# Attention phase: cost model that spreads the row-max chunks over the TensorE steps, and the ones-row setup on GpSimd

A Trainium2 kernel in raw Bass, reviewed for correctness before it was run.

## The reference

~~~python
import numpy as np
import jax
import jax.numpy as jnp
def _softmax(x, axis=-1):
    return jax.nn.softmax(x, axis=axis)
def _gelu(x):
    return jax.nn.gelu(x, approximate=True)
def _silu(x):
    return jax.nn.silu(x)
def _sigmoid(x):
    return jax.nn.sigmoid(x)
def _layernorm(x, axis=-1, eps=1e-05):
    m = jnp.mean(x, axis=axis, keepdims=True)
    v = jnp.var(x, axis=axis, keepdims=True)
    return (x - m) / jnp.sqrt(v + eps)
def _scatter_add(tgt, idx, src, axis=0):
    return tgt.at[idx].add(src)
def _segment_sum(src, seg, n):
    return jax.ops.segment_sum(src, seg, n)
kernel_name = 'mk_prb_d1_jaxref_r2_cb913a'
def setup_inputs(seed: int=0):
    np.random.seed(seed)
    _w = jnp.asarray
    def _L0_attn_setup():
        import jax, jax.numpy as jnp
        import numpy as np
        D_EMB = 512
        D_ATTN = 512
        NUM_HEADS = 16
        HEAD_DIM = D_ATTN // NUM_HEADS
        SEQ = 1024
        BS = 2
        key = jax.random.key(seed)
        ks = jax.random.split(key, 6)
        s = 1.0 / np.sqrt(D_EMB)
        return {'x': jax.random.normal(ks[0], (BS, SEQ, D_EMB), dtype=jnp.float32), 'W_q': jax.random.uniform(ks[1], (D_ATTN, D_EMB), jnp.float32, -s, s), 'W_k': jax.random.uniform(ks[2], (D_ATTN, D_EMB), jnp.float32, -s, s), 'W_v': jax.random.uniform(ks[3], (D_ATTN, D_EMB), jnp.float32, -s, s), 'W_o': jax.random.uniform(ks[4], (D_ATTN, D_ATTN), jnp.float32, -s, s), 'b_o': jax.random.uniform(ks[5], (D_ATTN,), jnp.float32, -s, s)}
    _L0_attn_in = _L0_attn_setup()
    def _L0_ffn_setup():
        import jax, jax.numpy as jnp
        import numpy as np
        DIM = 512
        def _reference_tuple_inner(x, W_r, W_k, W_v, mu_r, mu_k):
            B, T, C = x.shape
            x_prev = jnp.concatenate([jnp.zeros((B, 1, C), x.dtype), x[:, :-1, :]], axis=1)
            xr = mu_r * x + (1.0 - mu_r) * x_prev
            xk = mu_k * x + (1.0 - mu_k) * x_prev
            r = jax.nn.sigmoid(jnp.einsum('btc,dc->btd', xr, W_r))
            k = jnp.einsum('btc,dc->btd', xk, W_k)
            k_act = jnp.square(jax.nn.relu(k))
            out = r * jnp.einsum('btc,dc->btd', k_act, W_v)
            new_state = x[:, -1, :]
            return (out, new_state)
        key = jax.random.key(seed)
        ks = jax.random.split(key, 6)
        B, T, C = (8, 1024, DIM)
        x = jax.random.normal(ks[0], (B, T, C), dtype=jnp.float32)
        s = 1.0 / np.sqrt(C)
        W_r = jax.random.uniform(ks[1], (C, C), jnp.float32, -s, s)
        W_k = jax.random.uniform(ks[2], (C, C), jnp.float32, -s, s)
        W_v = jax.random.uniform(ks[3], (C, C), jnp.float32, -s, s)
        mu_r = jax.random.uniform(ks[4], (C,), jnp.float32)
        mu_k = jax.random.uniform(ks[5], (C,), jnp.float32)
        return {'x': x, 'W_r': W_r, 'W_k': W_k, 'W_v': W_v, 'mu_r': mu_r, 'mu_k': mu_k}
    _L0_ffn_in = _L0_ffn_setup()
    _d = {'L0_attn_x': _L0_attn_in['x'], 'L0_attn_W_q': _L0_attn_in['W_q'], 'L0_attn_W_k': _L0_attn_in['W_k'], 'L0_attn_W_v': _L0_attn_in['W_v'], 'L0_attn_W_o': _L0_attn_in['W_o'], 'L0_attn_b_o': _L0_attn_in['b_o'], 'L0_ffn_W_r': _L0_ffn_in['W_r'], 'L0_ffn_W_k': _L0_ffn_in['W_k'], 'L0_ffn_W_v': _L0_ffn_in['W_v'], 'L0_ffn_mu_r': _L0_ffn_in['mu_r'], 'L0_ffn_mu_k': _L0_ffn_in['mu_k']}
    _x0 = _d['L0_attn_x']
    _d['L0_attn_x'] = jax.random.normal(jax.random.fold_in(jax.random.key(seed), 1), (4, 2048, 512), dtype=_x0.dtype)
    del _x0
    return _d
def reference(L0_attn_x, L0_attn_W_q, L0_attn_W_k, L0_attn_W_v, L0_attn_W_o, L0_attn_b_o, L0_ffn_W_r, L0_ffn_W_k, L0_ffn_W_v, L0_ffn_mu_r, L0_ffn_mu_k):
    def _L0_attn_ref(x, W_q, W_k, W_v, W_o, b_o):
        import jax, jax.numpy as jnp
        import numpy as np
        D_EMB = 512
        D_ATTN = 512
        NUM_HEADS = 16
        HEAD_DIM = D_ATTN // NUM_HEADS
        SEQ = 1024
        BS = 2
        bs, seq_len, _ = x.shape
        q = jnp.einsum('bse,ae->bsa', x, W_q).reshape(bs, seq_len, NUM_HEADS, HEAD_DIM)
        k = jnp.einsum('bse,ae->bsa', x, W_k).reshape(bs, seq_len, NUM_HEADS, HEAD_DIM)
        v = jnp.einsum('bse,ae->bsa', x, W_v).reshape(bs, seq_len, NUM_HEADS, HEAD_DIM)
        q = q.transpose(0, 2, 1, 3)
        k = k.transpose(0, 2, 1, 3)
        v = v.transpose(0, 2, 1, 3)
        scores = jnp.einsum('bhqd,bhkd->bhqk', q, k)
        causal = jnp.tril(jnp.ones((seq_len, seq_len), dtype=bool))
        scores = jnp.where(causal, scores, -jnp.inf)
        attn = jax.nn.softmax(scores / np.sqrt(HEAD_DIM), axis=-1)
        ctx = jnp.einsum('bhqk,bhkd->bhqd', attn, v)
        ctx = ctx.transpose(0, 2, 1, 3).reshape(bs, seq_len, D_ATTN)
        return jnp.einsum('bsa,oa->bso', ctx, W_o) + b_o
    def _L0_ffn_ref(x, W_r, W_k, W_v, mu_r, mu_k):
        import jax, jax.numpy as jnp
        import numpy as np
        DIM = 512
        def _reference_tuple_inner(x, W_r, W_k, W_v, mu_r, mu_k):
            B, T, C = x.shape
            x_prev = jnp.concatenate([jnp.zeros((B, 1, C), x.dtype), x[:, :-1, :]], axis=1)
            xr = mu_r * x + (1.0 - mu_r) * x_prev
            xk = mu_k * x + (1.0 - mu_k) * x_prev
            r = jax.nn.sigmoid(jnp.einsum('btc,dc->btd', xr, W_r))
            k = jnp.einsum('btc,dc->btd', xk, W_k)
            k_act = jnp.square(jax.nn.relu(k))
            out = r * jnp.einsum('btc,dc->btd', k_act, W_v)
            new_state = x[:, -1, :]
            return (out, new_state)
        return _reference_tuple_inner(x, W_r, W_k, W_v, mu_r, mu_k)[0]
    x = L0_attn_x
    xn = _layernorm(x, axis=-1)
    x = x + _L0_attn_ref(xn, L0_attn_W_q, L0_attn_W_k, L0_attn_W_v, L0_attn_W_o, L0_attn_b_o) + _L0_ffn_ref(xn, L0_ffn_W_r, L0_ffn_W_k, L0_ffn_W_v, L0_ffn_mu_r, L0_ffn_mu_k)
    return x
_drawn_inputs = setup_inputs
def setup_inputs(seed=0):
    import zlib
    import numpy as np
    out = dict(_drawn_inputs(seed))
    spreads = {}
    factors = {'L0_attn_W_q': 6.755, 'L0_attn_W_k': 6.449, 'L0_ffn_W_r': 3.158, 'L0_ffn_mu_r': 6.455}
    for name, (base, spread) in spreads.items():
        noise = np.random.default_rng([zlib.crc32(name.encode()), seed]).standard_normal(out[name].shape)
        drawn = base * np.exp(spread * noise) if base else spread * noise
        out[name] = jnp.asarray(drawn.astype(out[name].dtype))
    for name, factor in factors.items():
        out[name] = (out[name] * factor).astype(out[name].dtype)
    return out
~~~

## The kernel before

This version passed the check below.

Parts that the change does not touch are left out, as marked.

~~~python
from contextlib import ExitStack
import concourse.bass as bass
from concourse import mybir
F32 = mybir.dt.float32
F32R = mybir.dt.float32r
BF16 = mybir.dt.bfloat16
ALU = mybir.AluOpType
ACT = mybir.ActivationFunctionType
AX_X = mybir.AxisListType.X
P = 128
B, T, D = 4, 2048, 512
H, HD = 16, 32
HG = P // HD
G = H // HG
BLK = 512
NB = T // BLK
ET = D // P
TT = BLK // P
QK_ROWS = 3 * HD
SCALE = float(HD) ** -0.5
EPS = 1e-5
MASKED = -1e30
FIRST = 1
DMA_FIRST = 16
# ... lines 25 to 29 left out
def project_and_ffn(nc, x, w_t, b_o, mu_r, mu_k, q_hi, q_lo, k_hi, k_lo, v_all, part):
    NT = 2 * G + 4 * TT
    RING = 6
    Q0, K0, V0, R0, C0, F0 = 0, G, 2 * G, 2 * G + TT, 2 * G + 2 * TT, 2 * G + 3 * TT
    NS = 4
    with ExitStack() as ctx:
        def sb(name, shape, dt=F32):
            return ctx.enter_context(nc.sbuf_tensor(name, shape, dt))
        def sem(name):
            return ctx.enter_context(nc.semaphore(name))
# ... lines 40 to 63 left out
        ring = [ctx.enter_context(nc.psum_tensor(f"ring{s}", [P, BLK], F32)) for s in range(RING)]
        tps = [ctx.enter_context(nc.psum_tensor(f"tps{s}", [P, BLK], F32)) for s in range(2)]
# ... lines 66 to 103 left out
        LAST_READER = [(qk_done, Q0, 2 * G), (v_done, V0, TT), (tanh_done, R0, TT), (relu_done, C0, TT),
                       (f_done, F0, TT)]
        def wait_ring(eng, n0, m):
            i, blk = n0
            prev = blk * NT + m - RING
            for done, first, count in LAST_READER:
                if prev < 0:
                    eng.wait_ge(done, i * (NB * count) + FIRST)
                elif first <= prev % NT < first + count:
                    eng.wait_ge(done, i * (NB * count) + prev // NT * count + prev % NT - first + 1 + FIRST)
        with nc.Block() as block:
            @block.sync
            def _(sp):
# ... lines 117 to 128 left out
                with sp.Fori(0, B) as i:
                    for blk in range(NB):
                        for m in range(2 * G):
                            c = blk * 2 * G + m
                            g = m % G
                            hi, lo = (q_hi, q_lo) if m < K0 else (k_hi, k_lo)
                            rows = bass.ds(i * (G * P) + g * P, P)
                            sp.wait_ge(qk_done, i * (NB * 2 * G) + c + 1 + FIRST)
# ... lines 137 to 151 left out
                        nxt = blk + 2
                        row = i * T + nxt * BLK if nxt < NB else ((i + 1) % B) * T + (nxt - NB) * BLK
                        sp.dma_start(xb[blk % 2][:], x[bass.ds(row, BLK), :].rearrange("(t p) d -> p t d", p=P)
                                     ).then_inc(x_ld[blk % 2], 16)
# ... lines 156 to 162 left out
            @block.gpsimd
            def _(pool):
                nc.gpsimd.memset(ident[:], 1.0).then_inc(ones_set, 1)
                pool.wait_ge(ones_set, 1)
                nc.gpsimd.affine_select(out=ident[:], in_=ident[:], compare_op=ALU.is_equal, fill=0.0, base=0,
                                        pattern=[[-1, P]], channel_multiplier=1).then_inc(ident_set, 1)
                pool.wait_ge(small_ld, 48)
                def residual(buf, n):
                    pool.wait_ge(xn_done, n)
                    for t in range(TT):
                        nc.gpsimd.tensor_tensor(buf[:, t, :], buf[:, t, :], bias[:], ALU.add).then_inc(res_done, 1)
                residual(xb[0], TT)
                with pool.Fori(0, B) as i:
                    for blk in range(NB):
                        n = i * NB + blk
                        residual(xb[(blk + 1) % 2], (n + 2) * TT)
                        for t in range(TT):
                            c = blk * TT + t
                            pool.wait_ge(f_done, i * (NB * TT) + c + 1 + FIRST)
                            pool.wait_ge(res_done, (n + 1) * TT)
                            nc.gpsimd.tensor_tensor(f_out[c % 2][:], f_out[c % 2][:], xb[blk % 2][:, t, :],
                                                    ALU.add).then_inc(part_done, 1)
            @block.scalar
            def _(act):
# ... lines 187 to 208 left out
                with act.Fori(0, B) as i:
                    for blk in range(NB):
# ... lines 211 to 239 left out
                        for t in range(TT):
                            act.wait_ge(tile_done, tile0 + C0 + t + 1)
                            if t >= 2:
                                act.wait_ge(clo_done, n * TT + t - 1 + FIRST)
                            else:
                                act.wait_ge(clo_done, n * TT + FIRST)
                            nc.scalar.activation(relu[t % 2][:], ring[(blk * NT + C0 + t) % RING][:], ACT.Relu)\
# ... lines 247 to 252 left out
            def _(dve):
# ... lines 254 to 287 left out
                with dve.Fori(0, B) as i:
                    for blk in range(NB):
# ... lines 290 to 322 left out
                        if blk < NB - 1:
                            nc.vector.tensor_copy(xf[:, :, 0:1], xf[:, :, BLK:BLK + 1]).then_inc(col_zero, 1)
                        else:
                            nc.vector.memset(xf[:, :, 0:1], 0.0).then_inc(col_zero, 1)
                        s = (blk + 1) % 2
                        moments(xb[s], s, i * 32 + (16 if s else 32) + 16 * ((blk - (1 - s)) // 2 if s else (blk - 1) // 2), n + 1)
                        split_tile(6)
                        split_tile(7)
# ... lines 331 to 361 left out
                            dve.wait_ge(part_stored[c % 2], i * (NB * TT // 2 * 16) + 16 * (c // 2) + DMA_FIRST)
                            nc.vector.tensor_tensor(f_out[c % 2][:], ring[(blk * NT + F0 + t) % RING][:],
                                                    gate[:, t, :], ALU.mult).then_inc(f_done, 1)
            @block.tensor
            def _(pe):
                def transposes(n, first=False):
                    pe.wait_ge(xn_done, (n + 1) * TT)
                    for e in range(ET):
                        if e >= 2:
                            pe.wait_ge(xf_done, n * ET + e - 1)
                        elif e == 0 and not first:
                            pe.wait_ge(xf_done, n * ET)
                        for t in range(TT):
                            last = nc.tensor.transpose(tps[e % 2][:, t * P:(t + 1) * P], xn[:, t, e * P:(e + 1) * P],
                                                       ident[:])
                        last.then_inc(t_done, 1)
                def product(n0, m, pairs, operand=None):
                    wait_ring(pe, n0, m)
                    out = ring[(n0[1] * NT + m) % RING]
                    for k, (lhs, rhs) in enumerate(pairs):
                        if operand and k % 3 == 0:
                            pe.wait_ge(operand[0], operand[1] + k // 3 + 1)
                        last = nc.tensor.matmul(out[:], lhs, rhs, start=(k == 0), stop=(k == len(pairs) - 1))
                    last.then_inc(tile_done, 1)
                def channels_out(a, w, cols):
                    return [(wx[:, e, cols], ax[:, e, :]) for e in range(ET)
                            for wx, ax in ((w_hi[w], a[0]), (w_hi[w], a[1]), (w_lo[w], a[0]))]
                def tokens_out(a, w, cols):
                    return [(ax[:, e, cols], wx[:, e, :]) for e in range(ET)
                            for ax, wx in ((a[0], w_hi[w]), (a[0], w_lo[w]), (a[1], w_hi[w]))]
                a, b = (a_hi, a_lo), (b_hi, b_lo)
                tile = [slice(t * P, (t + 1) * P) for t in range(4)]
                pe.wait_ge(ident_set, 1)
                transposes(0, first=True)
                pe.wait_ge(w_split, 6)
                with pe.Fori(0, B) as i:
                    for blk in range(NB):
                        n = i * NB + blk
                        n0 = (i, blk)
                        for g in range(G):
                            product(n0, Q0 + g, channels_out(a, 0, tile[g]), (xlo_done, n * ET) if g == 0 else None)
                        for g in range(G):
                            product(n0, K0 + g, channels_out(a, 1, tile[g]))
                        for t in range(TT):
                            product(n0, V0 + t, tokens_out(a, 2, tile[t]))
                        pe.wait_ge(mlo_done, n * 2 + 1 + FIRST)
                        for t in range(TT):
                            product(n0, R0 + t, tokens_out(b, 3, tile[t]))
                        pe.wait_ge(mlo_done, n * 2 + 2 + FIRST)
                        for t in range(TT):
                            product(n0, C0 + t, channels_out(a, 4, tile[t]))
                        transposes(n + 1)
                        for t in range(TT):
                            product(n0, F0 + t, tokens_out(b, 5, tile[t]),
                                    (clo_done, n * TT + FIRST) if t == 0 else None)
def attention(nc, q_hi, q_lo, k_hi, k_lo, v_all, ctx_t):
    NG = B * G
    KT = T // P
    STEPS = [TT * (j + 1) for j in range(NB)]
    S0 = [sum(STEPS[:j]) for j in range(NB)]
    NSTEP = sum(STEPS)
    NPAIR = NSTEP // 2
    NPR = 4
    NX = 3
    ENTRY = []
    for j in range(NB):
        chunks = [(j, h, r, c) for h in range(HG) for r in range(TT) for c in range(j + 1)]
        ENTRY += chunks[:2 * NX] + ([(j - 1,)] if j else []) + chunks[2 * NX:]
    ENTRY.append((NB - 1,))
    NENT = len(ENTRY)
    TAKEN = [sum(len(x) > 1 for x in ENTRY[:e + 1]) for e in range(NENT)]
    NTAKE = TAKEN[-1]
    AHEAD = 76
    ROWS_AHEAD = sum(len(x) == 1 for x in ENTRY[:AHEAD])
    def share_out():
        pieces = []
        for n in range(NSTEP):
            j = max(j for j in range(NB) if S0[j] <= n)
            r = n - S0[j] - j * TT
            w = BLK - max(r, 0) * P
            qk = max(w, 2 * P) + (P if r >= 0 else 0)
            pieces += [qk, qk, 4 * w, qk, qk, 4 * w if n % 2 else 0]
        cost = [0 if len(x) == 1 else 140 + (BLK if x[3] < x[0] else (x[2] + 1) * P)
                for x in ENTRY[AHEAD:] + ENTRY[:AHEAD]]
        out, done, spent = [], 0, 0
        for x in pieces:
            spent += x
            until = done
            while until < NENT and sum(cost[:until + 1]) * sum(pieces) <= spent * sum(cost):
                until += 1
            out.append((AHEAD + done, AHEAD + until))
            done = until
        out[-1] = (out[-1][0], AHEAD + NENT)
        return out
    SHARE = share_out()
    NPIECE = len(SHARE) // NSTEP
    def step(x):
        over, n = divmod(x, NSTEP)
        j = max(j for j in range(NB) if S0[j] <= n)
        return over, j, n - S0[j], n
    def unit_ended(x, last):
        over, j, kt, n = step(x)
        return over * NB + j if x >= 0 and kt == STEPS[j] - 1 and not (last and over == 2) else None
    PEEL = 6
    NPAIRS = NG // 2
    PAIR = 2 * NSTEP
    def entries_of(x, last):
        over, j, kt, n = step(x)
        pieces = [[(over + p // NENT, p % NENT) for p in range(*SHARE[n * NPIECE + k])] for k in range(NPIECE)]
        return [[x for x in piece if not (last and x[0] >= 2)] for piece in pieces]
    def bank(place, period):
        return place % period % NX
    def bank_before(place, period):
        at = place % period
        return place - NX if at >= NX else place - at - 1 - (period - 1 - at) % NX
    with ExitStack() as ctx:
        def sb(name, shape, dt=F32):
            return ctx.enter_context(nc.sbuf_tensor(name, shape, dt))
        def sem(name):
            return ctx.enter_context(nc.semaphore(name))
        qs = [sb(f"q_stack{s}", [P, HG, T], F32R) for s in range(2)]
        ks = [sb(f"k_stack{s}", [P, HG, T], F32R) for s in range(2)]
        vs = [sb(f"v_group{s}", [P, KT, P]) for s in range(2)]
        pr = [sb(f"probs{s}", [P, HG, BLK]) for s in range(NPR)]
        o_sb = [sb(f"o_sb{s}", [P, BLK]) for s in range(2)]
        s_sb = [sb(f"s_sb{s}", [P, BLK]) for s in range(2)]
        o_n = [sb(f"o_norm{s}", [P, BLK]) for s in range(2)]
        tri = sb("tri", [P, BLK])
        junk = [sb(f"junk{s}", [P, BLK]) for s in range(NX)]
        m_part = sb("m_part", [P, HG * TT, NB])
        m_neg = [sb(f"m_neg{s}", [P, HG * TT]) for s in range(2)]
        m_row = [sb(f"m_row{s}", [HG * TT, P], F32R) for s in range(2)]
        ident = sb("ident2", [P, P])
        ident_b = sb("ident_b", [P, P], BF16)
        tri_b = sb("tri_b", [P, P], BF16)
        ones = sb("ones", [P, HD])
        sT = [ctx.enter_context(nc.psum_tensor(f"scores_t{h}", [P, BLK], F32)) for h in range(NX)]
        mx = [ctx.enter_context(nc.psum_tensor(f"scores{s}", [P, BLK], F32)) for s in range(NX)]
        o_ps = ctx.enter_context(nc.psum_tensor("o_ps", [P, BLK], F32))
        s_ps = ctx.enter_context(nc.psum_tensor("s_ps", [P, BLK], F32))
        q_ld = [[sem(f"q_loaded{s}{j}") for j in range(NB)] for s in range(2)]
        kv_ld = [[sem(f"kv_loaded{s}{j}") for j in range(NB)] for s in range(2)]
        m_ld = [sem(f"m_loaded{j}") for j in range(NB)]
        o_st = [sem(f"o_stored{s}") for s in range(2)]
        cst0 = sem("const_base")
        cst = sem("const_ready")
        one_rows = sem("one_rows_ready")
        mm_done = sem("chunk_done")
        mx_freed = sem("chunk_taken")
        neg_done = sem("m_neg_ready")
        row_done = sem("m_row_ready")
        qk_done = sem("scores_t_done")
        ex_done = sem("probs_done")
        pv_done = sem("pv_done")
        pair_done = sem("pair_added")
        sm_done = sem("sum_done")
        o_cp = sem("o_copied")
        s_cp = sem("s_copied")
        rc_done = sem("recip_done")
        on_done = sem("o_norm_done")
        with nc.Block() as block:
            def load_q(sp, g, par, j):
                src = [a[bass.ds(g * P, P), j * BLK:(j + 1) * BLK].rearrange("(h d) t -> d h t", h=HG)
                       for a in (q_hi, q_hi, q_lo)]
# ... lines 526 to 530 left out
                       for a in (k_hi, k_lo, k_hi)]
                for c in range(3):
                    sp.dma_start(ks[par][c * HD:(c + 1) * HD, :, j * BLK:(j + 1) * BLK].bitcast(F32), src[c]
                                 ).then_inc(kv_ld[par][j], 16)
                sp.dma_start(vs[par][:, j * TT:(j + 1) * TT, :],
                             v_all[bass.ds(g * T + j * BLK, BLK), :].rearrange("(t p) c -> p t c", p=P)
                             ).then_inc(kv_ld[par][j], 16)
            def store_m(sp, mg, par, j):
                u = j % 2
                sp.wait_ge(row_done, mg * NB + j + 1)
                for h in range(HG):
                    sp.dma_start(qs[par][QK_ROWS:QK_ROWS + 1, h, j * BLK:(j + 1) * BLK].bitcast(F32),
                                 m_row[u][h * TT:(h + 1) * TT, :].bitcast(F32)).then_inc(m_ld[j], 16)
            @block.sync
            def _(sp):
                start_counters(sp, [on_done], o_st)
                for j in range(NB):
                    load_kv(sp, 0, 0, j)
                    load_q(sp, 0, 0, j)
                for j in range(NB):
                    load_kv(sp, 1, 1, j)
                    load_q(sp, 1, 1, j)
                for j in range(ROWS_AHEAD):
                    store_m(sp, 0, 0, j)
                def store_o(g0, u):
                    par, j = divmod(u, NB)
                    sp.wait_ge(on_done, g0 * NB + u + 1 + FIRST)
                    sp.dma_start(ctx_t[bass.ds((g0 + par) * P, P), j * BLK:(j + 1) * BLK], o_n[u % 2][:]
                                 ).then_inc(o_st[u % 2], 16)
                def body(g0, last):
                    for par in range(2):
                        g = g0 + par
                        for j in range(NB):
                            u = par * NB + j
                            if not last:
                                if j == NB - 1:
                                    for c in range(NB - 1):
                                        sp.wait_ge(pv_done, g * NSTEP + S0[j] + (c + 1) * TT)
                                        load_kv(sp, g + 2, par, c)
                            if u >= 1:
                                store_o(g0, u - 1)
                            if j < NB - ROWS_AHEAD:
                                store_m(sp, g, par, ROWS_AHEAD + j)
                            elif not (last and par == 1):
                                store_m(sp, g + 1, 1 - par, j - (NB - ROWS_AHEAD))
                            if not last:
                                sp.wait_ge(qk_done, g * (NSTEP * HG) + (S0[j] + STEPS[j]) * HG)
                                load_q(sp, g + 2, par, j)
                        if not last:
                            sp.wait_ge(pv_done, (g + 1) * NSTEP)
                            load_kv(sp, g + 2, par, NB - 1)
                    store_o(g0, 2 * NB - 1)
                with sp.Fori(0, NPAIRS - 1) as i:
                    body(2 * i, False)
                body(NG - 2, True)
                for s in range(2):
                    sp.wait_ge(o_st[s], NG * NB // 2 * 16 + DMA_FIRST)
            @block.gpsimd
            def _(pool):
                nc.gpsimd.memset(ones[:], 1.0).then_inc(cst, 1)
                nc.gpsimd.memset(ident[:], 1.0).then_inc(cst0, 1)
                nc.gpsimd.memset(tri[:], 0.0).then_inc(cst0, 1)
                nc.gpsimd.memset(ident_b[:], 1.0).then_inc(cst0, 1)
                nc.gpsimd.memset(tri_b[:], 0.0).then_inc(cst0, 1)
                pool.wait_ge(cst0, 4)
                nc.gpsimd.affine_select(out=ident_b[:], in_=ident_b[:], compare_op=ALU.is_equal, fill=0.0, base=0,
                                        pattern=[[-1, P]], channel_multiplier=1).then_inc(cst, 1)
                nc.gpsimd.affine_select(out=tri_b[:], in_=tri_b[:], compare_op=ALU.is_ge, fill=MASKED, base=0,
                                        pattern=[[1, P]], channel_multiplier=-1).then_inc(cst, 1)
                nc.gpsimd.affine_select(out=ident[:], in_=ident[:], compare_op=ALU.is_equal, fill=0.0, base=0,
                                        pattern=[[-1, P]], channel_multiplier=1).then_inc(cst, 1)
                nc.gpsimd.affine_select(out=tri[:, BLK - P:BLK], in_=tri[:, BLK - P:BLK], compare_op=ALU.is_ge,
                                        fill=MASKED, base=0, pattern=[[-1, P]], channel_multiplier=1).then_inc(cst, 1)
                pool.wait_ge(cst, 5)
                for s in range(2):
                    pool.wait_ge(one_rows, s)
                    nc.gpsimd.memset(ks[s][QK_ROWS:QK_ROWS + 1, :, :].bitcast(F32), 1.0).then_inc(one_rows, 1)
                pool.wait_ge(one_rows, 2)
                def at(g0, x, last):
                    over, j, kt, n = step(x)
                    g = g0 + over
                    if n % 2 == 1 and not (last and over == 2):
                        col = max(kt - j * TT, 0) * P
                        pool.wait_ge(ex_done, (g * NSTEP + n + 1) * HG)
                        pool.wait_ge(pv_done, g * NSTEP + n)
                        even, odd = pr[(x - 1) % NPR], pr[x % NPR]
                        nc.gpsimd.tensor_tensor(even[:, :, col:], even[:, :, col:], odd[:, :, col:], ALU.add)\
                            .then_inc(pair_done, 1)
                    u = unit_ended(x - 6, last)
                    if u is not None:
                        pool.wait_ge(rc_done, (g0 * NB + u + 1) * TT)
                        pool.wait_ge(o_st[u % 2], (g0 * NB + u - u % 2) * 8 + DMA_FIRST)
                        nc.gpsimd.tensor_tensor(o_n[u % 2][:], o_sb[u % 2][:], s_sb[u % 2][:], ALU.mult)\
                            .then_inc(on_done, 1)
                for x in range(PEEL):
                    at(0, x, False)
                with pool.Fori(0, NPAIRS - 1) as i:
                    for x in range(PEEL, PAIR + PEEL):
                        at(2 * i, x, False)
                for x in range(PEEL, PAIR + PEEL):
                    at(NG - 2, x, True)
            @block.scalar
            def _(act):
                def at(g0, x, last):
                    over, j, kt, n = step(x)
                    g = g0 + over
                    if not (last and over == 2):
                        col = max(kt - j * TT, 0) * P
                        if x >= NPR:
                            act.wait_ge(sm_done, g0 * NPAIR + (x - NPR) // 2 + 1)
                        for h in range(HG):
                            act.wait_ge(qk_done, (g * NSTEP + n) * HG + h + 1)
                            nc.scalar.activation(pr[x % NPR][:, h, col:], sT[bank(x * HG + h, PAIR * HG)][:, col:],
                                                 ACT.Exp, scale=SCALE).then_inc(ex_done, 1)
                    u = unit_ended(x - 1, last)
                    if u is not None:
                        act.wait_ge(on_done, g0 * NB + max(u - 1, 0) + FIRST)
                        act.wait_ge(pv_done, g0 * NSTEP + x)
                        nc.scalar.activation(o_sb[u % 2][:], o_ps[:], ACT.Copy).then_inc(o_cp, 1)
                    u = unit_ended(x - 2, last)
                    if u is not None:
                        act.wait_ge(sm_done, g0 * NPAIR + (x - 1) // 2)
                        nc.scalar.activation(s_sb[u % 2][:], s_ps[:], ACT.Copy).then_inc(s_cp, 1)
                for x in range(PEEL):
                    at(0, x, False)
                with act.Fori(0, NPAIRS - 1) as i:
                    for x in range(PEEL, PAIR + PEEL):
                        at(2 * i, x, False)
                for x in range(PEEL, PAIR + PEEL):
                    at(NG - 2, x, True)
            @block.vector
            def _(dve):
                dve.wait_ge(cst, 5)
                def take(mg0, over, e, first=False):
                    mg = mg0 + over
                    s = bank(over * NENT + e - AHEAD, 2 * NENT)
                    dve.wait_ge(mm_done, mg * NENT + e + 1)
                    if len(ENTRY[e]) == 1:
                        j, = ENTRY[e]
                        if j >= 2:
                            dve.wait_ge(m_ld[j - 2], (mg + 1) * (HG * 16))
                        elif not first:
                            dve.wait_ge(m_ld[j + 2], mg * (HG * 16))
                        nc.vector.tensor_copy(m_row[j % 2][:], mx[s][0:HG * TT, 0:P]).then_inc(row_done, 1)
                        return
                    j, h, r, c = ENTRY[e]
                    if (h, r, c) == (0, 0, 0) and not (first and j == 0):
                        dve.wait_ge(neg_done, mg * NB + j)
                    dst = m_part[:, h * TT + r, c:c + 1]
                    if c < j:
                        nc.vector.tensor_reduce(dst, mx[s][:], AX_X, ALU.max).then_inc(mx_freed, 1)
                    else:
                        w = (r + 1) * P
                        dve.nop(nofuse=True)
                        nc.vector.tensor_tensor_reduce(
                            out=junk[s][:, 0:w], in0=mx[s][:, 0:w], in1=tri[:, BLK - w:BLK], scale=1.0,
                            scalar=MASKED, op0=ALU.add, op1=ALU.max, accum_out=dst).then_inc(mx_freed, 1)
                    if (h, r, c) == (HG - 1, TT - 1, j):
                        dve.wait_ge(mx_freed, mg * NTAKE + TAKEN[e])
                        nc.vector.tensor_reduce(m_neg[j % 2][:], m_part[:, :, 0:j + 1], AX_X, ALU.max,
                                                negate=True).then_inc(neg_done, 1)
                for e in range(AHEAD):
                    take(0, 0, e, first=True)
                def at(g0, x, last):
# ... lines 695 to 711 left out
            def _(pe):
                pe.wait_ge(cst, 5)
                def entry(i, over, e, first=False):
                    mpar, mg = over % 2, 2 * i + over
                    place = over * NENT + e - AHEAD
                    dst = mx[bank(place, 2 * NENT)]
                    if not (first and e < NX):
                        og, oe = divmod(bank_before(place, 2 * NENT) + AHEAD, NENT)
                        if len(ENTRY[oe]) == 1:
                            pe.wait_ge(row_done, (2 * i + og) * NB + ENTRY[oe][0] + 1)
                        else:
                            pe.wait_ge(mx_freed, (2 * i + og) * NTAKE + TAKEN[oe])
                    if len(ENTRY[e]) == 1:
                        j, = ENTRY[e]
                        pe.wait_ge(neg_done, mg * NB + j + 1)
                        nc.tensor.transpose(dst[0:HG * TT, 0:P], m_neg[j % 2][:], ident[:]).then_inc(mm_done, 1)
                        return
                    j, h, r, c = ENTRY[e]
                    if (h, r, c) == (0, 0, 0):
                        pe.wait_ge(kv_ld[mpar][j], (i + over // 2 + 1) * 64)
                        pe.wait_ge(q_ld[mpar][j], (i + over // 2 + 1) * 48)
                    w = BLK if c < j else max((r + 1) * P, 2 * P)
                    q0 = j * BLK + r * P
                    nc.tensor.matmul(dst[:, 0:w], qs[mpar][0:QK_ROWS, h, q0:q0 + P],
                                     ks[mpar][0:QK_ROWS, h, c * BLK:c * BLK + w], start=True, stop=True)\
                        .then_inc(mm_done, 1)
                def scores(g0, x, h):
# ... lines 739 to 741 left out
                    dst = sT[bank(q, PAIR * HG)]
                    if kt == 0 and h == 0:
                        pe.wait_ge(m_ld[j], (g0 + over + 1) * (HG * 16))
                    if q >= NX:
                        pe.wait_ge(ex_done, g0 * (NSTEP * HG) + bank_before(q, PAIR * HG) + 1)
                    col = min(max(kt - j * TT, 0) * P, BLK - 2 * P)
                    last = nc.tensor.matmul(dst[:, col:], ks[par][0:QK_ROWS + 1, h, kt * P:(kt + 1) * P],
                                            qs[par][0:QK_ROWS + 1, h, j * BLK + col:(j + 1) * BLK],
# ... lines 750 to 755 left out
                def side_by_side(dst, x, lhs):
                    over, j, kt, n = step(x)
                    col = max(kt - j * TT, 0) * P
                    for h in range(HG):
                        last = nc.tensor.matmul(dst[h * HD:(h + 1) * HD, col:], lhs[h], pr[x % NPR][:, h, col:],
                                                start=(kt == 0), stop=(kt >= STEPS[j] - (1 if dst is o_ps else 2)))
                    return last
                def weigh(g0, x):
                    over, j, kt, n = step(x)
                    pe.wait_ge(ex_done, (g0 * NSTEP + x + 1) * HG)
                    if kt == 0 and x > 0:
                        pe.wait_ge(o_cp, (g0 + over) * NB + j)
                    side_by_side(o_ps, x, [vs[over % 2][:, kt, h * HD:(h + 1) * HD] for h in range(HG)])\
                        .then_inc(pv_done, 1)
                def total(g0, x):
                    over, j, kt, n = step(x)
                    if kt == 0 and x > 0:
                        pe.wait_ge(s_cp, (g0 + over) * NB + j)
                    pe.wait_ge(pair_done, g0 * NPAIR + x // 2 + 1)
                    side_by_side(s_ps, x, [ones[:]] * HG).then_inc(sm_done, 1)
                def at(i, g0, x, last):
                    entries = entries_of(x, last)
                    def begin(piece):
                        for over, e in entries[piece]:
                            entry(i, over, e)
                    live = not (last and x >= PAIR)
                    if live:
                        scores(g0, x, 0)
                        begin(0)
                        scores(g0, x, 1)
                        begin(1)
                    if x >= 1 and not (last and x > PAIR):
                        weigh(g0, x - 1)
                    if live:
# ... lines 790 to 793 left out
                        begin(4)
                    if x >= 3 and x % 2 == 1 and not (last and x - 3 >= PAIR):
                        total(g0, x - 3)
                    if live:
                        begin(5)
                for e in range(AHEAD):
                    entry(0, 0, e, first=True)
                pe.wait_ge(one_rows, 2)
                for x in range(PEEL):
                    at(0, 0, x, False)
# ... lines 804 to 808 left out
def project_out(nc, ctx_t, w_o, part, out):
    NBLK = B * NB
    with ExitStack() as ctx:
        def sb(name, shape, dt=F32):
            return ctx.enter_context(nc.sbuf_tensor(name, shape, dt))
        def sem(name):
            return ctx.enter_context(nc.semaphore(name))
# ... lines 816 to 822 left out
        ps = [ctx.enter_context(nc.psum_tensor(f"out_ps{s}", [P, D], F32)) for s in range(2 * TT)]
# ... lines 824 to 829 left out
        clo = sem("ctx_lo_ready")
        done = sem("out_tile_done")
        added = sem("out_added")
        stored = [sem(f"out_stored{s}") for s in range(2)]
        with nc.Block() as block:
            @block.sync
            def _(sp):
                start_counters(sp, [clo, done, added], stored)
                sp.dma_start(w_raw[:], w_o.rearrange("(t p) a -> p t a", p=P)).then_inc(w_ld, 16)
                with sp.Fori(0, B) as i:
                    for j in range(NB):
# ... lines 841 to 843 left out
                        if j >= 2:
                            sp.wait_ge(clo, n - 1 + FIRST)
                        else:
                            sp.wait_ge(clo, i * NB + FIRST)
                        sp.dma_start(c_raw[s][:], ctx_t[bass.ds(i * (G * P), G * P), j * BLK:(j + 1) * BLK]
# ... lines 849 to 855 left out
            def _(act):
                act.wait_ge(w_ld, 16)
                nc.scalar.activation(w_hi[:], w_raw[:], ACT.Copy).then_inc(whi, 1)
                with act.Fori(0, B) as i:
                    for j in range(NB):
# ... lines 861 to 863 left out
                        act.wait_ge(c_ld[s], half * 16 + 16)
                        act.wait_ge(done, (i * NB + max(j - 1, 0)) * TT + FIRST)
                        nc.scalar.activation(c_hi[s][:], c_raw[s][:], ACT.Copy).then_inc(chi, 1)
                        if j >= 1:
# ... lines 868 to 873 left out
            @block.gpsimd
            def _(pool):
                with pool.Fori(0, B) as i:
                    for j in range(NB):
                        s = j % 2
                        pool.wait_ge(chi, i * NB + j + 1)
                        nc.gpsimd.tensor_tensor(c_lo[s][:], c_raw[s][:], c_hi[s][:].bitcast(F32), ALU.subtract)\
                            .then_inc(clo, 1)
            @block.vector
            def _(dve):
                dve.wait_ge(whi, 1)
                nc.vector.tensor_tensor(w_lo[:], w_raw[:], w_hi[:].bitcast(F32), ALU.subtract).then_inc(wlo, 1)
                with dve.Fori(0, B) as i:
                    for j in range(NB):
# ... lines 888 to 891 left out
                        for t in range(TT):
                            dve.wait_ge(done, n * TT + t + 1 + FIRST)
                            nc.vector.tensor_tensor(res[s][:, t, :], ps[s * TT + t][:], res[s][:, t, :], ALU.add)\
                                .then_inc(added, 1)
            @block.tensor
            def _(pe):
                pe.wait_ge(wlo, 1)
                with pe.Fori(0, B) as i:
                    for j in range(NB):
                        s = j % 2
                        n = i * NB + j
                        pe.wait_ge(clo, n + 1 + FIRST)
                        pe.wait_ge(added, (i * NB + max(j - 1, 0)) * TT + FIRST)
                        for t in range(TT):
                            pairs = [(ax[:, e, t * P:(t + 1) * P], wx[:, e, :]) for e in range(ET)
                                     for ax, wx in ((c_hi[s], w_hi), (c_hi[s], w_lo), (c_lo[s], w_hi))]
                            for k, (lhs, rhs) in enumerate(pairs):
                                last = nc.tensor.matmul(ps[s * TT + t][:], lhs, rhs, start=(k == 0),
                                                        stop=(k == len(pairs) - 1))
                            last.then_inc(done, 1)
def build_program(nc, x, w_t, w_o, b_o, mu_r, mu_k, out):
    def scratch(name, shape, dt=F32):
        return nc.dram_tensor(name, shape, dt, kind="Internal").ap()
# ... lines 915 to 921 left out
def kernel(**inputs):
# ... lines 923 to 939 left out
    h = {k: nc.dram_tensor(f"in_{k}", v.shape, _mybir.dt.from_np(v.dtype), kind="ExternalInput").ap()
         for k, v in laid.items()}
    out = nc.dram_tensor("out_0", (B * T, D), _mybir.dt.float32, kind="ExternalOutput").ap()
# ... lines 943 to 946 left out
~~~

## The change

The row-max pre-pass of the next query blocks is interleaved with the attention steps. The new `share_out` sizes that interleaving in nanoseconds: TensorE time per piece, VectorE time per chunk, and an 820 ns charge for steps in which VectorE also does normalisation work. Entries are handed out as VectorE gains spare time, so it should be loaded evenly and TensorE should stall less. The two memsets of the ones rows touch different buffers, so the wait between them is dropped.

~~~diff
--- before.py
+++ after.py
@@ -433,22 +433,29 @@
     NTAKE = TAKEN[-1]
     AHEAD = 76
     ROWS_AHEAD = sum(len(x) == 1 for x in ENTRY[:AHEAD])
     def share_out():
-        pieces = []
+        pe_work, dve_work = [], []
         for n in range(NSTEP):
             j = max(j for j in range(NB) if S0[j] <= n)
             r = n - S0[j] - j * TT
             w = BLK - max(r, 0) * P
-            qk = max(w, 2 * P) + (P if r >= 0 else 0)
-            pieces += [qk, qk, 4 * w, qk, qk, 4 * w if n % 2 else 0]
-        cost = [0 if len(x) == 1 else 140 + (BLK if x[3] < x[0] else (x[2] + 1) * P)
-                for x in ENTRY[AHEAD:] + ENTRY[:AHEAD]]
-        out, done, spent = [], 0, 0
-        for x in pieces:
-            spent += x
+            qk = (max(w, 2 * P) + (P if r >= 0 else 0)) / 2.4
+            pe_work += [qk, qk, 4 * w / 2.4, qk, qk, 4 * w / 2.4 if n % 2 else 0]
+            dve_work += [0] * 5 + [820 if 1 <= n - S0[j] <= TT else 0]
+        cost = []
+        for x in ENTRY[AHEAD:] + ENTRY[:AHEAD]:
+            if len(x) == 1:
+                cost.append(900 if x[0] == NB - 1 else 250)
+            else:
+                cost.append(80 + (BLK if x[3] < x[0] else (x[2] + 1) * P) / 0.96)
+        rate = (sum(cost) + sum(dve_work)) / sum(pe_work)
+        out, done, spare = [], 0, 0
+        for a, b in zip(pe_work, dve_work):
+            spare += a * rate - b
             until = done
-            while until < NENT and sum(cost[:until + 1]) * sum(pieces) <= spent * sum(cost):
+            while until < NENT and cost[until] <= spare:
+                spare -= cost[until]
                 until += 1
             out.append((AHEAD + done, AHEAD + until))
             done = until
         out[-1] = (out[-1][0], AHEAD + NENT)
@@ -602,9 +609,8 @@
                 nc.gpsimd.affine_select(out=tri[:, BLK - P:BLK], in_=tri[:, BLK - P:BLK], compare_op=ALU.is_ge,
                                         fill=MASKED, base=0, pattern=[[-1, P]], channel_multiplier=1).then_inc(cst, 1)
                 pool.wait_ge(cst, 5)
                 for s in range(2):
-                    pool.wait_ge(one_rows, s)
                     nc.gpsimd.memset(ks[s][QK_ROWS:QK_ROWS + 1, :, :].bitcast(F32), 1.0).then_inc(one_rows, 1)
                 pool.wait_ge(one_rows, 2)
                 def at(g0, x, last):
                     over, j, kt, n = step(x)
~~~

## The check

The check is the build for the chip, then a run in the instruction-level simulator with its race detector on. The run must end, and the outputs must be finite and agree with the reference within bounds. The ways it can end:

A. it passes
B. a data race: two accesses to the same memory (SBUF, PSUM or DRAM) that nothing orders, a PSUM bank conflict among them
C. a semaphore race: a wait that different increments can meet, or an increment or clear that is not ordered with a wait and can change what the wait sees
D. deadlock or hang: instructions wait on each other for ever, whether the build finds the cycle, the simulator stops, or the run times out
E. NaN or inf turns up in an output or on the way
F. wrong values: finite, but they differ from the reference by more than the check allows
G. a read of memory that was never written or still holds another tile's data, or an access out of bounds
H. the build refuses the kernel: no space, an operand or instruction that the hardware rules do not allow, or a check of the builder such as low-precision accumulation
I. the chip stops the program with an error

## The review, before the run

**Ones rows.** The memsets write row 96 of `ks[0]` and of `ks[1]`, which are separate tensors. The loads write rows 0 to 95 only. Pool and PE both wait for `one_rows` 2, which needs both increments. The `cst0` memsets already use this form, so this is safe.

**Consistency of the new share.** `pe_work` and `dve_work` both have 6 items per step, so `NPIECE` stays 6. PE and DVE both read `SHARE`, so order, `mx` banks and the counts on `mm_done` and `mx_freed` still match. The last tuple is still forced to `AHEAD + NENT`. Tile shapes, dtypes and numerics are unchanged.

**Buffer reuse.** `load_q` and `load_kv` overwrite `qs` and `ks` only after `qk_done` or `pv_done` of late steps. Those are safe as long as each block's chunks precede its scores. `m_row` and `m_neg` reuse follows DVE's entry order with its waits on `mm_done`, `neg_done` and `m_ld`, whatever the share.

**Deadlines of the row entries.** This place deserves the least trust. `scores` at `kt == 0 and h == 0` does `pe.wait_ge(m_ld[j], (g0 + over + 1) * (HG * 16))`. `m_ld[j]` rises only through `store_m`, which waits for `row_done`. That in turn needs the row entry `(j,)` to have gone through PE and DVE. PE is in order, so the row entry must precede its unit's first `scores`. Nothing in `share_out` enforces this.

Constants: `STEPS` = 4, 8, 12, 16; `S0` = 0, 4, 12, 24; `NENT` = 164. Row 2 is entry 104 and row 3 is entry 163. With `AHEAD` = 76 their positions are 28 and 87. Their deadlines are steps 12 and 24.

PE work in ns:
- Four diagonal steps take 1920 + 2133.3 + 1066.7 + 1066.7 = 6186.7.
- Four off-diagonal steps take 8533.3.
- The total is 75946.7, and steps 0 to 23 take 44160.

DVE cost:
- An off-diagonal chunk costs 613.3. Diagonal chunks cost 213.3, 346.7, 480 and 613.3. The rows cost 250, 250, 250 and 900.
- The sum is 58880 + 26453.3 + 1650 = 86983.3.
- The `dve_work` charge is 15 × 820 = 12300, because unit 0 has only three charged steps.
- `rate` = 99283.3 / 75946.7 = 1.30728.

Row 2 needs 11893.3 + 3280 + 250 = 15423.3. Net credit is about 14323 after step 7 and about 16013 after step 8, so it lands in step 8. That is in time.

Row 3 needs the block-2 tail (11893.3), all of block 3 (36053.3) and the two rows (250 + 900), which is 49096.7. Credit through step 23 is 44160 × 1.30728 − 11 × 820 = 48709.4. All block-3 chunks fit (48196.7), but `spare` is then about 513 against a row cost of 900. Step 24 adds 278.9 per score piece: 791.6 after piece 0 and 1070.5 after piece 1. Row 3 therefore lands in piece 1 of step 24.

In `at`, step 24 starts with `scores(g0, x, 0)`, ahead of `begin(0)` and `begin(1)`. For group 0 PE waits there for `m_ld[3]` to reach 64. SP sits in `store_m` on `row_done` 4. DVE's take of entry 163 waits for `mm_done` 164, and PE has issued 163 entries. The transpose that would release them stands behind PE's own wait. ACT and Pool then starve too.

The old model put row 3 at 51464 / 92032 = 0.559 of the work. Step 23 ends at 0.581 there, so the row came in step 22 and the order held. The 900 charge and the 820 ns deductions push it past the boundary.

The stall comes in the first `Fori` trip, at x = 24. No wrong value or unordered access is visible before it.

A 3%, B 1%, C 1%, D 93%, E 0.5%, F 0.5%, G 0.5%, H 0.3%, I 0.2%.

Forecast: D

## The result

The version deadlocked.

~~~text
DeadlockException: Deadlock detected!
simulate(): machine quiescent with 6 timeline(s) still parked — deadlock:
  core 0 I-10667: parked on SemWait { wait: SyncWait { sync_type: semaphore, id: 174, ant_name: Some("scores_t_done"), wait_mode: sem_ge_reg, wait_value: None, wait_reg: Some("Activation_tmp_10664") }, receive_overhead_ns: 8 }
  core 0 I-31306: parked on SemWait { wait: SyncWait { sync_type: semaphore, id: 175, ant_name: Some("probs_done"), wait_mode: sem_ge_reg, wait_value: None, wait_reg: Some("Pool_tmp_8698") }, receive_overhead_ns: 8 }
  core 0 I-31474: parked on DeviceAcquire { device: Engine { engine: Activation, component: WAIT_STAGE }, role: OTHER, parts: DeviceParts { mask: 65535, mode: 0 } }
  core 0 I-31883: parked on SemWait { wait: SyncWait { sync_type: semaphore, id: 170, ant_name: Some("chunk_done"), wait_mode: sem_ge_reg, wait_value: None, wait_reg: Some("DVE_tmp_16179") }, receive_overhead_ns: 11 }
  core 0 I-32362: parked on SemWait { wait: SyncWait { sync_type: semaphore, id: 164, ant_name: Some("m_loaded3"), wait_mode: sem_ge_reg, wait_value: None, wait_reg: Some("PE_tmp_21723") }, receive_overhead_ns: 12 }
  core 0 I-7417: parked on SemWait { wait: SyncWait { sync_type: semaphore, id: 173, ant_name: Some("m_row_ready"), wait_mode: sem_ge_reg, wait_value: None, wait_reg: Some("SP_tmp_7414") }, receive_overhead_ns: 0 }
  Core 0: DVE waits for PE, PE waits for SP, SP waits for DVE.
  The program has branches, so an instruction said to be still to come may never run.
  Core 0: DVE is stuck at I-31883 (FusedRegOps, just before kernel.py:680): chunk_done (Sem170) is 163 and must be >= 164. PE I-20212 (Matmult, kernel.py:741) adds 1 on each pass of its loop, and PE is stuck in that loop at I-32362; 560 more instructions would add to it.
  Core 0: PE is stuck at I-32362 (FusedRegOps, just before kernel.py:754): m_loaded3 (Sem164) is 0 and must be >= 64. SP I-7417 (DMACopy, kernel.py:549) would add 16, but SP is stuck at it; 15 more instructions would add to it.
  Core 0: SP is stuck at I-7417 (DMACopy, kernel.py:549): m_row_ready (Sem173) is 3 and must be >= 4. DVE I-15647 (TensorCopy, kernel.py:680) adds 1 on each pass of its loop, and DVE is stuck in that loop at I-31883; 13 more instructions would add to it.
  Core 0: PL is stuck at I-31306 (FusedRegOps, just before kernel.py:623): probs_done (Sem175) is 96 and must be >= 104. ACT I-9654 (Activation, kernel.py:649) adds 1 on each pass of its loop, and ACT is stuck in that loop at I-10667; 615 more instructions would add to it.
[cut]
~~~

## The repair

A later version passed the same check. Against the failing version:

~~~diff
--- before.py
+++ after.py
@@ -425,19 +425,19 @@
     NX = 3
     ENTRY = []
     for j in range(NB):
         chunks = [(j, h, r, c) for h in range(HG) for r in range(TT) for c in range(j + 1)]
         ENTRY += chunks[:2 * NX] + ([(j - 1,)] if j else []) + chunks[2 * NX:]
     ENTRY.append((NB - 1,))
     NENT = len(ENTRY)
     TAKEN = [sum(len(x) > 1 for x in ENTRY[:e + 1]) for e in range(NENT)]
     NTAKE = TAKEN[-1]
-    AHEAD = 76
+    AHEAD = 96
     ROWS_AHEAD = sum(len(x) == 1 for x in ENTRY[:AHEAD])
     def share_out():
         pe_work, dve_work = [], []
         for n in range(NSTEP):
             j = max(j for j in range(NB) if S0[j] <= n)
             r = n - S0[j] - j * TT
             w = BLK - max(r, 0) * P
             qk = (max(w, 2 * P) + (P if r >= 0 else 0)) / 2.4
             pe_work += [qk, qk, 4 * w / 2.4, qk, qk, 4 * w / 2.4 if n % 2 else 0]
~~~

## Why

**The fault.** The new `share_out` places the row entry `(3,)` one step too late. In `scores`, PE waits at `kt == 0 and h == 0` with `pe.wait_ge(m_ld[j], (g0 + over + 1) * (HG * 16))`. `m_ld[3]` rises only through `store_m`. That waits for `row_done`, which DVE raises only after PE has issued the row entry's transpose. So row 3 (entry 163, the last) must be handed out before the unit `j` = 3 begins at step 24. Nothing in `share_out` enforces this.

**The arithmetic.** With `AHEAD` = 76, row 3 is at position 87.
- The entries up to and including it cost 11893.3 (block-2 tail), 36053.3 (block 3) and 1150 (rows 2 and 3), or 49096.7.
- `rate` is 99283.3 / 75946.7 = 1.30728.
- Steps 0 to 23 hold 44160 ns of PE work and 11 of the 15 charges of 820, so the credit is 57729.4 − 9020 = 48709.4.
- That is 387 short. The credit only rises after step 16, so no earlier moment offers more.
- Step 24 adds 278.9 per score piece, so row 3 lands in piece 1 of step 24.

**The order in code.** In `at` for x = 24, PE runs `scores(g0, x, 0)`, `begin(0)`, `scores(g0, x, 1)`, `begin(1)`. The waiter is in the first call; the transpose of entry 163 is in the fourth, on the same in-order engine.
- PE waits for `m_loaded3`, which is 0 and must reach 64.
- SP, in `store_m`, waits for `m_row_ready`, which is 3 and must be 4.
- DVE, in `take`, waits for `chunk_done`, which is 163 and must be 164. The missing increment is the transpose behind PE's own wait.

`probs_done` at 96 is 24 steps of 4 heads, so the scores and exponentials of steps 0 to 23 were complete (the `weigh` of step 23 comes after PE's wait). ACT, parked on `scores_t_done`, and Pool, which needs 104, starve behind PE.

**Which part of the model does it.** The 820 charges take 9020 before step 24. Through the higher `rate` they give back only 12300 × 0.581 = 7152. By the same arithmetic (not run):
- with row 3 costed at 250 and the charges kept, the credit is 48331 against 48447 needed, still late;
- with the 900 kept and the charges removed, row 3 lands in step 22, in time.

The old proportional model also put row 3 in step 22 (51464 / 92032 = 0.559, against 0.567 at that step's end). It met the deadline without enforcing it.

**The repair.** `AHEAD = 96` moves 20 entries, worth 10666.7, out of the stretch before row 3 and into the prologue for group 0 or the preceding group's share for later ones. Total cost and `rate` do not change. Row 3 now needs 38430. Credit is 37275 after step 18 and 38948 after piece 2 of step 19, so row 3 lands in step 19, five steps before its deadline. Row 2 lands in step 2. `ROWS_AHEAD` stays 2, since row 2 is entry 104, so SP's store order is unchanged.

This cures the cycle for these constants rather than silencing a check: the transpose really precedes the wait. The deadline is still not enforced, so another change of costs or `AHEAD` could bring the fault back. A direct guard would be an assertion that every row entry handed out in its own group's share has a step below `S0[j]` (not run); rows handed out in the preceding group's share count their steps in that group.

The dropped `pool.wait_ge(one_rows, s)` has nothing to do with it: the repair leaves it dropped and passes.

The runs do not separate the 820 charges from the 900 cost, nor show how much margin other values would leave.

## On a chip

A chip would hang too: PE, SP and DVE each wait on a semaphore whose increment comes after another's wait in an in-order stream, whatever the timing. This rests on the code and on the Trainium skill's "Debugging Trainium Hangs", which names an unsatisfiable set of semaphore waits as a cause of kernel hangs; no chip run is shown.

## The review in hindsight

The review was right, and its numbers match the tool's: `m_loaded3` 64, `m_row_ready` 4, `chunk_done` 163 against 164. The step that decided it was to treat the row entries as having deadlines ("PE is in order, so the row entry must precede its unit's first `scores`"). It then computed the credit through step 23, 48709.4 against 49096.7, instead of trusting that the new split still met it.

One sentence could be sharper: "The 900 charge and the 820 ns deductions push it past the boundary." It names both without weighing them. Repeating the sum with one of them removed shows that the 820 charges alone make row 3 late and the 900 alone does not: 11 of the 15 charges fall before step 24, while only 58 % of the PE work does.

## What to carry to other kernels

When a change re-times how interleaved work is handed out, find every item whose result the same in-order engine waits for later, and work out its new slot against that wait. Here the counts and the entry order shared by PE and DVE stayed consistent, and the program still hung because one item slid from step 22 to step 24. A cost model that only balances load does not enforce such deadlines, so compute them with the real constants.
